# GRU gate biases moved from a split-bf16 matmul into the activation's bias operand; z sigmoid and its product split per channel half; shorter PE warm-up

A Trainium2 kernel in raw Bass, reviewed for correctness before it was run.

## The reference

~~~python
import numpy as np
import jax
import jax.numpy as jnp
def _softmax(x, axis=-1):
    return jax.nn.softmax(x, axis=axis)
def _gelu(x):
    return jax.nn.gelu(x, approximate=True)
def _silu(x):
    return jax.nn.silu(x)
def _sigmoid(x):
    return jax.nn.sigmoid(x)
def _layernorm(x, axis=-1, eps=1e-05):
    m = jnp.mean(x, axis=axis, keepdims=True)
    v = jnp.var(x, axis=axis, keepdims=True)
    return (x - m) / jnp.sqrt(v + eps)
def _scatter_add(tgt, idx, src, axis=0):
    return tgt.at[idx].add(src)
def _segment_sum(src, seg, n):
    return jax.ops.segment_sum(src, seg, n)
kernel_name = 'mk_cond_resid_d1_seqx_r4_8652c8'
def setup_inputs(seed: int=0):
    np.random.seed(seed)
    _w = jnp.asarray
    def _rec_inputs():
        import jax
        import jax.numpy as jnp
        _rk = jax.random.key(seed)
        x = 0.0001044 + 1 * jax.random.normal(jax.random.fold_in(_rk, 1), (32, 256, 256), jnp.float32)
        _lenS = 256 - jax.random.randint(jax.random.fold_in(_rk, 7), (32,), 0, max(1, 256 // 4) + 1, jnp.int32)
        _lenS2 = 256 - jax.random.randint(jax.random.fold_in(_rk, 8), (32,), 0, max(1, 256 // 4) + 1, jnp.int32)
        cond_1024 = 0.00141218 + 0.997886 * jax.random.normal(jax.random.fold_in(_rk, 11), (32, 256), jnp.float32)
        return (x, cond_1024)
    x, cond_1024 = _rec_inputs()
    def _L0_cond_setup():
        import jax, jax.numpy as jnp
        import numpy as np
        B, T, C = (64, 128, 256)
        key = jax.random.key(seed)
        ks = jax.random.split(key, 17)
        s_in = 1.0 / np.sqrt(C)
        def lin(kw, kb, fan_in):
            s = 1.0 / np.sqrt(fan_in)
            W = jax.random.uniform(kw, (C, fan_in), jnp.float32, -s, s)
            b = jax.random.uniform(kb, (C,), jnp.float32, -s, s)
            return (W, b)
        Wxz, bxz = lin(ks[0], ks[1], C)
        Whz, bhz = lin(ks[2], ks[3], C)
        Wxr, bxr = lin(ks[4], ks[5], C)
        Whr, bhr = lin(ks[6], ks[7], C)
        Wxh, bxh = lin(ks[8], ks[9], C)
        Whh, bhh = lin(ks[10], ks[11], C)
        Whq, bhq = lin(ks[12], ks[13], C)
        X = jax.random.normal(ks[14], (B, T, C), jnp.float32)
        h0 = jax.random.normal(ks[15], (B, C), jnp.float32)
        return {'X': X, 'h0': h0, 'Wxz': Wxz, 'bxz': bxz, 'Whz': Whz, 'bhz': bhz, 'Wxr': Wxr, 'bxr': bxr, 'Whr': Whr, 'bhr': bhr, 'Wxh': Wxh, 'bxh': bxh, 'Whh': Whh, 'bhh': bhh, 'Whq': Whq, 'bhq': bhq}
    _L0_cond_all = _L0_cond_setup()
    _L0_cond_in = {k: v for k, v in _L0_cond_all.items() if k in ('Wxz', 'bxz', 'Whz', 'bhz', 'Wxr', 'bxr', 'Whr', 'bhr', 'Wxh', 'bxh', 'Whh', 'bhh', 'Whq', 'bhq')}
    del _L0_cond_all
    return {'x': x, 'cond_1024': cond_1024, 'L0_cond_Wxz': _L0_cond_in['Wxz'], 'L0_cond_bxz': _L0_cond_in['bxz'], 'L0_cond_Whz': _L0_cond_in['Whz'], 'L0_cond_bhz': _L0_cond_in['bhz'], 'L0_cond_Wxr': _L0_cond_in['Wxr'], 'L0_cond_bxr': _L0_cond_in['bxr'], 'L0_cond_Whr': _L0_cond_in['Whr'], 'L0_cond_bhr': _L0_cond_in['bhr'], 'L0_cond_Wxh': _L0_cond_in['Wxh'], 'L0_cond_bxh': _L0_cond_in['bxh'], 'L0_cond_Whh': _L0_cond_in['Whh'], 'L0_cond_bhh': _L0_cond_in['bhh'], 'L0_cond_Whq': _L0_cond_in['Whq'], 'L0_cond_bhq': _L0_cond_in['bhq']}
def reference(x, cond_1024, L0_cond_Wxz, L0_cond_bxz, L0_cond_Whz, L0_cond_bhz, L0_cond_Wxr, L0_cond_bxr, L0_cond_Whr, L0_cond_bhr, L0_cond_Wxh, L0_cond_bxh, L0_cond_Whh, L0_cond_bhh, L0_cond_Whq, L0_cond_bhq):
    import jax
    import jax.numpy as jnp
    def _L0_cond_ref(X, h0, Wxz, bxz, Whz, bhz, Wxr, bxr, Whr, bhr, Wxh, bxh, Whh, bhh, Whq, bhq):
        import jax, jax.numpy as jnp
        import numpy as np
        B, T, C = (64, 128, 256)
        Xz = jnp.einsum('btc,hc->tbh', X, Wxz) + bxz
        Xr = jnp.einsum('btc,hc->tbh', X, Wxr) + bxr
        Xh = jnp.einsum('btc,hc->tbh', X, Wxh) + bxh
        def step(H, xs):
            xz, xr, xh = xs
            Z = jax.nn.sigmoid(xz + H @ Whz.T + bhz)
            R = jax.nn.sigmoid(xr + H @ Whr.T + bhr)
            H_tilda = jnp.tanh(xh + R * H @ Whh.T + bhh)
            H_new = Z * H + (1.0 - Z) * H_tilda
            Y = H_new @ Whq.T + bhq
            return (H_new, Y)
        _, Ys = jax.lax.scan(step, h0, (Xz, Xr, Xh))
        return jnp.transpose(Ys, (1, 0, 2))
    x = x + _L0_cond_ref(x, cond_1024, L0_cond_Wxz, L0_cond_bxz, L0_cond_Whz, L0_cond_bhz, L0_cond_Wxr, L0_cond_bxr, L0_cond_Whr, L0_cond_bhr, L0_cond_Wxh, L0_cond_bxh, L0_cond_Whh, L0_cond_bhh, L0_cond_Whq, L0_cond_bhq)
    return x
_drawn_inputs = setup_inputs
def setup_inputs(seed=0):
    import zlib
    import numpy as np
    out = dict(_drawn_inputs(seed))
    spreads = {}
    factors = {'L0_cond_bxz': 21.65,
     'L0_cond_Whz': 3.845,
     'L0_cond_bhz': 23.279,
     'L0_cond_Wxr': 8.0,
     'L0_cond_bxr': 64.0,
     'L0_cond_Whr': 40.972,
     'L0_cond_bhr': 64.0,
     'L0_cond_bxh': 3.155,
     'L0_cond_bhh': 3.53}
    for name, (base, spread) in spreads.items():
        noise = np.random.default_rng([zlib.crc32(name.encode()), seed]).standard_normal(out[name].shape)
        drawn = base * np.exp(spread * noise) if base else spread * noise
        out[name] = jnp.asarray(drawn.astype(out[name].dtype))
    for name, factor in factors.items():
        out[name] = (out[name] * factor).astype(out[name].dtype)
    return out
~~~

## The kernel before

This version passed the check below.

~~~python
import concourse.bass as bass
from concourse import mybir
from contextlib import ExitStack
B = 32
T = 256
C = 256
P = 128
K = C // P
NQ = P // B
GS = P // B
NG = T // GS
UG = 2
US = UG * GS
NIT = NG // UG
DMA = 16
Z, R, N = range(3)
PARTS = 3
BR = 4
BK = 32 * PARTS
WARM = 140
def gru_kernel(nc, xt, xrows, h0t, wx, whz, whr, whh, whq, bias, bq, halves, out):
    fp32 = mybir.dt.float32
    bf16 = mybir.dt.bfloat16
    ALU = mybir.AluOpType
    ACT = mybir.ActivationFunctionType
    ctx = ExitStack()
    with ctx:
        def sb(name, shape, dt=fp32):
            return ctx.enter_context(nc.sbuf_tensor(name, shape, dt))
        def pb(name):
            return ctx.enter_context(nc.psum_tensor(name, [P, 2 * P * K], fp32))
        def sem(name):
            return ctx.enter_context(nc.semaphore(name))
        wx_sb = sb("wx_sb", [P, 3, K, C])
        whz_sb = sb("whz_sb", [P, K, C])
        whr_sb = sb("whr_sb", [P, K, C])
        whh_sb = sb("whh_sb", [P, K, C])
        whq_sb = sb("whq_sb", [P, K, C])
        b_raw = sb("b_raw", [BR, 3, P])
        b_rest = sb("b_rest", [BR, PARTS - 1, 3, P])
        b_low = sb("b_low", [BR, PARTS, 3, P], bf16)
        b_parts = sb("b_parts", [BK, 3, P], bf16)
        halves_raw = sb("halves_raw", [BK, 2, P])
        halves_sb = sb("halves_sb", [BK, 2, P], bf16)
        bq_sb = sb("bq_sb", [P, C])
        ones_sb = sb("ones_sb", [P, P], bf16)
        xt_sb = sb("xt_sb", [P, UG, K, P])
        xrow_sb = sb("xrow_sb", [P, UG, C])
        orow_sb = sb("orow_sb", [P, UG, C])
        h_sb = sb("h_sb", [P, K, US, B])
        r_sb = sb("r_sb", [P, K, B])
        rh_sb = sb("rh_sb", [P, K, B])
        z_sb = sb("z_sb", [P, K, B])
        zh_sb = sb("zh_sb", [P, K, B])
        c_sb = sb("c_sb", [P, K, B])
        u_sb = sb("u_sb", [P, K, B])
        rc_ps = [[pb(f"rc_ps{p}{o}") for o in range(K)] for p in range(UG)]
        z_ps = [pb(f"z_ps{p}") for p in range(UG)]
        y_ps = pb("y_ps")
        s_wx = sem("s_wx")
        s_wh = sem("s_wh")
        s_b = sem("s_b")
        s_bq = sem("s_bq")
        s_init = sem("s_init")
        s_xt = [sem(f"s_xt{p}") for p in range(UG)]
        s_rows = [sem(f"s_rows{p}") for p in range(UG)]
        s_zero = sem("s_zero")
        s_ones = sem("s_ones")
        s_split = sem("s_split")
        s_bias = sem("s_bias")
        s_xt_used = sem("s_xt_used")
        s_r_ps = [sem(f"s_r_ps{o}") for o in range(K)]
        s_z_ps = sem("s_z_ps")
        s_c_ps = [sem(f"s_c_ps{o}") for o in range(K)]
        s_y_ps = sem("s_y_ps")
        s_r = [sem(f"s_r{o}") for o in range(K)]
        s_z = sem("s_z")
        s_c = [sem(f"s_c{o}") for o in range(K)]
        s_rh = [sem(f"s_rh{k}") for k in range(K)]
        s_u = [sem(f"s_u{k}") for k in range(K)]
        s_h = [sem(f"s_h{k}") for k in range(K)]
        s_xb = sem("s_xb")
        s_y = sem("s_y")
        block = ctx.enter_context(nc.Block())
        def iterations(eng, body):
            body(0, True, False)
            with eng.Fori(1, NIT - 1) as i:
                body(i, False, False)
            body(NIT - 1, False, True)
        @block.sync
        def _(sp):
            sp.dma_start(halves_raw[:], halves).then_inc(s_b, DMA)
            sp.dma_start(xt_sb[:, 0], xt[0]).then_inc(s_xt[0], DMA)
            for gate in (R, N, Z):
                sp.dma_start(wx_sb[:, gate], wx[gate]).then_inc(s_wx, DMA)
            sp.dma_start(whh_sb[:], whh).then_inc(s_wh, DMA)
            sp.dma_start(whq_sb[:], whq).then_inc(s_wh, DMA)
            for p in range(UG):
                sp.dma_start(xrow_sb[:, p], xrows[p]).then_inc(s_rows[p], DMA)
            def body(i, first, last):
                for p in range(UG):
                    g = i * UG + p
                    if not last:
                        sp.wait_ge(s_xt_used, g + 1)
                        sp.dma_start(xt_sb[:, p], xt[g + 2]).then_inc(s_xt[p], DMA)
                    if not (first and p == 0):
                        sp.wait_ge(s_y, g)
                        sp.dma_start(out[g - 1], orow_sb[:, 1 - p]).then_inc(s_rows[1 - p], DMA)
                        if not (last and p == 1):
                            sp.dma_start(xrow_sb[:, 1 - p], xrows[g + 1]).then_inc(s_rows[1 - p], DMA)
            iterations(sp, body)
            sp.wait_ge(s_y, NG)
            sp.dma_start(out[NG - 1], orow_sb[:, 1]).then_inc(s_rows[1], DMA)
            for p in range(UG):
                sp.wait_ge(s_rows[p], DMA * 2 * NIT)
        @block.scalar
        def _(act):
            act.dma_start(b_raw[:], bias).then_inc(s_b, DMA)
            act.dma_start(h_sb[:, :, US - 1], h0t).then_inc(s_init, DMA)
            act.dma_start(whr_sb[:], whr).then_inc(s_wh, DMA)
            act.dma_start(whz_sb[:], whz).then_inc(s_wh, DMA)
            act.dma_start(xt_sb[:, 1], xt[1]).then_inc(s_xt[1], DMA)
            act.dma_start(bq_sb[:], bq).then_inc(s_bq, DMA)
            def body(i, first, last):
                for u in range(US):
                    t = i * US + u
                    p, s = divmod(u, GS)
                    cols = slice(B * s, B * s + B)
                    for o in range(K):
                        act.wait_ge(s_r_ps[o], t + 1)
                        nc.scalar.activation(r_sb[:, o], rc_ps[p][o][:, B * s:B * s + B],
                                             ACT.Sigmoid).then_inc(s_r[o], 1)
                    act.wait_ge(s_z_ps, t + 1)
                    z_in = z_ps[p][:, 0:K * P].rearrange("p (o c) -> p o c", o=K)[:, :, cols]
                    nc.scalar.activation(z_sb[:], z_in, ACT.Sigmoid).then_inc(s_z, 1)
                    for o in range(K):
                        act.wait_ge(s_c_ps[o], t + 1)
                        nc.scalar.activation(c_sb[:, o], rc_ps[p][o][:, P + B * s:P + B * s + B],
                                             ACT.Tanh).then_inc(s_c[o], 1)
            iterations(act, body)
        @block.vector
        def _(dve):
            nc.vector.memset(ones_sb[:], 1.0).then_inc(s_ones, 1)
            nc.vector.memset(b_parts[:], 0.0).then_inc(s_zero, 1)
            dve.wait_ge(s_b, 2 * DMA)
            nc.vector.tensor_copy(halves_sb[:], halves_raw[:]).then_inc(s_bias, 1)
            dve.wait_ge(s_zero, 1)
            rest = b_raw[:]
            for q in range(PARTS):
                nc.vector.tensor_copy(b_low[:, q], rest).then_inc(s_split, 1)
                nc.vector.tensor_copy(b_parts[32 * q:32 * q + BR], rest).then_inc(s_bias, 1)
                if q < PARTS - 1:
                    dve.wait_ge(s_split, 2 * q + 1)
                    nc.vector.tensor_tensor(b_rest[:, q], rest, b_low[:, q],
                                            ALU.subtract).then_inc(s_split, 1)
                    dve.wait_ge(s_split, 2 * q + 2)
                    rest = b_rest[:, q]
            dve.wait_ge(s_init, DMA)
            dve.wait_ge(s_bq, DMA)
            def body(i, first, last):
                for u in range(US):
                    t = i * US + u
                    p, s = divmod(u, GS)
                    g = i * UG + p
                    old = h_sb[:, :, (u - 1) % US]
                    new = h_sb[:, :, u]
                    for k in range(K):
                        dve.wait_ge(s_r[k], t + 1)
                        nc.vector.tensor_tensor(rh_sb[:, k], r_sb[:, k], old[:, k],
                                                ALU.mult).then_inc(s_rh[k], 1)
                    dve.wait_ge(s_z, t + 1)
                    nc.vector.tensor_tensor(zh_sb[:], z_sb[:], old, ALU.mult)
                    for k in range(K):
                        dve.wait_ge(s_c[k], t + 1)
                        nc.vector.scalar_tensor_tensor(u_sb[:, k], z_sb[:, k], 1.0, c_sb[:, k],
                                                       ALU.subtract, ALU.mult,
                                                       reverse0=True).then_inc(s_u[k], 1)
                    for k in range(K):
                        dve.wait_ge(s_u[k], t + 1)
                        nc.vector.tensor_tensor(new[:, k], zh_sb[:, k], u_sb[:, k],
                                                ALU.add).then_inc(s_h[k], 1)
                    if s == GS - 2 and not (first and p == 0):
                        dve.wait_ge(s_rows[1 - p], DMA * (2 * (i - 1 + p) + 1))
                        nc.vector.tensor_tensor(xrow_sb[:, 1 - p], xrow_sb[:, 1 - p], bq_sb[:],
                                                ALU.add).then_inc(s_xb, 1)
                    if s == GS - 1 and not (first and p == 0):
                        dve.wait_ge(s_xb, g)
                        dve.wait_ge(s_y_ps, g)
                        nc.vector.tensor_tensor(orow_sb[:, 1 - p], y_ps[:, 0:C],
                                                xrow_sb[:, 1 - p], ALU.add).then_inc(s_y, 1)
            iterations(dve, body)
            dve.wait_ge(s_rows[1], DMA * (2 * NIT - 1))
            nc.vector.tensor_tensor(xrow_sb[:, 1], xrow_sb[:, 1], bq_sb[:], ALU.add).then_inc(s_xb, 1)
            dve.wait_ge(s_xb, NG)
            dve.wait_ge(s_y_ps, NG)
            nc.vector.tensor_tensor(orow_sb[:, 1], y_ps[:, 0:C], xrow_sb[:, 1], ALU.add).then_inc(s_y, 1)
        @block.tensor
        def _(pe):
            def mm(ps, weights, moving, start=False, **kw):
                return nc.tensor.matmul(ps, weights, moving, start=start, stop=False,
                                        skip_group_check=True, **kw)
            def state_part(ps, col, w, k, o, moving):
                for j in range(NQ):
                    q = slice(B * j, B * j + B)
                    last = mm(ps[q, col:col + B], w[:, k, P * o + B * j:P * o + B * j + B], moving[:, k],
                              tile_position=(0, B * j))
                return last
            def x_part(p, piece):
                bank, rest = divmod(piece, 2 * K)
                half, k = divmod(rest, K)
                ps = z_ps[p] if bank == K else rc_ps[p][bank]
                gate, o = (Z, half) if bank == K else ((R, N)[half], bank)
                if rest == 0:
                    mm(ps[:, 0:2 * P], b_parts[:, bank], halves_sb[:].rearrange("p h c -> p (h c)"),
                       start=True)
                last = mm(ps[:, P * half:P * half + P], wx_sb[:, gate, k, P * o:P * o + P], xt_sb[:, p, k])
                if piece == 6 * K - 1:
                    last.then_inc(s_xt_used, 1)
            def output_part(p, piece):
                half, k = divmod(piece, K)
                n = slice(P * half, P * half + P)
                last = mm(y_ps[:, n], h_sb[:, k, GS * p:GS * p + GS], whq_sb[:, k, n], start=piece == 0)
                if piece == 2 * K - 1:
                    last.then_inc(s_y_ps, 1)
            pe.wait_ge(s_ones, 1)
            for _ in range(WARM):
                mm(y_ps[:, 0:P], ones_sb[:], ones_sb[:], start=True)
            pe.wait_ge(s_bias, 1 + PARTS)
            pe.wait_ge(s_xt[0], DMA)
            pe.wait_ge(s_wx, 3 * DMA)
            for piece in range(6 * K):
                x_part(0, piece)
            pe.wait_ge(s_init, DMA)
            pe.wait_ge(s_wh, 4 * DMA)
            def body(i, first, last):
                for u in range(US):
                    t = i * US + u
                    p, s = divmod(u, GS)
                    g = i * UG + p
                    old = h_sb[:, :, (u - 1) % US]
                    for o in range(K):
                        for k in range(K):
                            if o == 0 and not (first and u == 0):
                                pe.wait_ge(s_h[k], t)
                            r_mm = state_part(rc_ps[p][o], B * s, whr_sb, k, o, old)
                        r_mm.then_inc(s_r_ps[o], 1)
                    for o in range(K):
                        for k in range(K):
                            z_mm = state_part(z_ps[p], P * o + B * s, whz_sb, k, o, old)
                    z_mm.then_inc(s_z_ps, 1)
                    for k in range(K):
                        pe.wait_ge(s_rh[k], t + 1)
                        for o in range(K):
                            if k == 0 and o == 1:
                                pe.wait_ge(s_r[1], t + 1)
                            c_mm = state_part(rc_ps[p][o], P + B * s, whh_sb, k, o, rh_sb)
                            if k == K - 1:
                                c_mm.then_inc(s_c_ps[o], 1)
                    if not (last and p == 1):
                        if s == 0:
                            pe.wait_ge(s_xt[1 - p], DMA * (i + 1 + p))
                        for piece in range(3 * s, 3 * s + 3):
                            x_part(1 - p, piece)
                    if not (first and p == 0):
                        if s == 0 and not (first and p == 1):
                            pe.wait_ge(s_y, g - 1)
                        output_part(1 - p, s)
            iterations(pe, body)
            pe.wait_ge(s_y, NG - 1)
            for k in range(K):
                pe.wait_ge(s_h[k], T)
            for piece in range(2 * K):
                output_part(1, piece)
def kernel(x, cond_1024, L0_cond_Wxz, L0_cond_bxz, L0_cond_Whz, L0_cond_bhz, L0_cond_Wxr, L0_cond_bxr,
           L0_cond_Whr, L0_cond_bhr, L0_cond_Wxh, L0_cond_bxh, L0_cond_Whh, L0_cond_bhh, L0_cond_Whq,
           L0_cond_bhq):
    import numpy as np
    import concourse.bacc as bacc
    from concourse.bass_utils import run_bass_kernel_spmd
    def contraction_first(w):
        return np.asarray(w).T.reshape(K, P, C).transpose(1, 0, 2)
    x = np.asarray(x)
    bx = {Z: L0_cond_bxz, R: L0_cond_bxr, N: L0_cond_bxh}
    bh = {Z: L0_cond_bhz, R: L0_cond_bhr, N: L0_cond_bhh}
    def bias_rows(gate, o):
        return [np.asarray(b[gate]).reshape(K, P)[o] for b in (bx, bh)]
    bias = np.stack([np.stack(bias_rows(R, o) + bias_rows(N, o)) for o in range(K)]
                    + [np.stack(bias_rows(Z, 0) + bias_rows(Z, 1))], axis=1)
    halves = np.zeros((BK, 2, P), np.float32)
    for q in range(PARTS):
        for half in range(2):
            halves[32 * q + 2 * half:32 * q + 2 * half + 2, half] = 1.0
    arrays = {
        "xt": x.transpose(2, 1, 0).reshape(K, P, NG, P).transpose(2, 1, 0, 3),
        "xrows": x.reshape(B, NG, GS, C).transpose(1, 2, 0, 3).reshape(NG, P, C),
        "h0t": np.asarray(cond_1024).T.reshape(K, P, B).transpose(1, 0, 2),
        "wx": np.stack([contraction_first(w) for w in (L0_cond_Wxz, L0_cond_Wxr, L0_cond_Wxh)]),
        "whz": contraction_first(L0_cond_Whz),
        "whr": contraction_first(L0_cond_Whr),
        "whh": contraction_first(L0_cond_Whh),
        "whq": contraction_first(L0_cond_Whq),
        "bias": bias,
        "bq": np.broadcast_to(np.asarray(L0_cond_bhq), (P, C)),
        "halves": halves,
    }
    nc = bacc.Bacc("TRN2", target_bir_lowering=False, num_devices=1)
    args, feed = [], {}
    for name, a in arrays.items():
        a = np.ascontiguousarray(a)
        feed[f"in_{name}_dram"] = a
        args.append(nc.dram_tensor(f"in_{name}_dram", a.shape, mybir.dt.from_np(a.dtype),
                                   kind="ExternalInput").ap())
    args.append(nc.dram_tensor("out_dram", (NG, P, C), mybir.dt.float32, kind="ExternalOutput").ap())
    gru_kernel(nc, *args)
    r = run_bass_kernel_spmd(nc, [feed], core_ids=[0])
    rows = r.results[0]["out_dram"]
    return rows.reshape(NG, GS, B, C).transpose(2, 0, 1, 3).reshape(B, T, C)
~~~

## The change

The kernel runs a 256-step GRU with a residual add. It keeps gate pre-activations in PSUM banks that are filled ahead of time with the input projections. This version drops the three-part bf16 bias matmul that used to open each bank. It adds the two biases of each gate once on VectorE into `b_sb` and passes a `[P, 1]` column as `bias=` to every sigmoid and tanh. The first input-projection matmul of a bank now opens the accumulation, z is evaluated one channel half at a time because each half has its own bias column, and the warm-up loop is cut to 100 matmuls.

~~~diff
--- before.py
+++ after.py
@@ -13,13 +13,10 @@
 US = UG * GS
 NIT = NG // UG
 DMA = 16
 Z, R, N = range(3)
-PARTS = 3
-BR = 4
-BK = 32 * PARTS
-WARM = 140
-def gru_kernel(nc, xt, xrows, h0t, wx, whz, whr, whh, whq, bias, bq, halves, out):
+WARM = 100
+def gru_kernel(nc, xt, xrows, h0t, wx, whz, whr, whh, whq, bx, bh, bq, out):
     fp32 = mybir.dt.float32
     bf16 = mybir.dt.bfloat16
     ALU = mybir.AluOpType
     ACT = mybir.ActivationFunctionType
@@ -35,14 +32,11 @@
         whz_sb = sb("whz_sb", [P, K, C])
         whr_sb = sb("whr_sb", [P, K, C])
         whh_sb = sb("whh_sb", [P, K, C])
         whq_sb = sb("whq_sb", [P, K, C])
-        b_raw = sb("b_raw", [BR, 3, P])
-        b_rest = sb("b_rest", [BR, PARTS - 1, 3, P])
-        b_low = sb("b_low", [BR, PARTS, 3, P], bf16)
-        b_parts = sb("b_parts", [BK, 3, P], bf16)
-        halves_raw = sb("halves_raw", [BK, 2, P])
-        halves_sb = sb("halves_sb", [BK, 2, P], bf16)
+        bx_sb = sb("bx_sb", [P, 3, K])
+        bh_sb = sb("bh_sb", [P, 3, K])
+        b_sb = sb("b_sb", [P, 3, K])
         bq_sb = sb("bq_sb", [P, C])
         ones_sb = sb("ones_sb", [P, P], bf16)
         xt_sb = sb("xt_sb", [P, UG, K, P])
         xrow_sb = sb("xrow_sb", [P, UG, C])
@@ -63,19 +57,17 @@
         s_bq = sem("s_bq")
         s_init = sem("s_init")
         s_xt = [sem(f"s_xt{p}") for p in range(UG)]
         s_rows = [sem(f"s_rows{p}") for p in range(UG)]
-        s_zero = sem("s_zero")
         s_ones = sem("s_ones")
-        s_split = sem("s_split")
         s_bias = sem("s_bias")
         s_xt_used = sem("s_xt_used")
         s_r_ps = [sem(f"s_r_ps{o}") for o in range(K)]
         s_z_ps = sem("s_z_ps")
         s_c_ps = [sem(f"s_c_ps{o}") for o in range(K)]
         s_y_ps = sem("s_y_ps")
         s_r = [sem(f"s_r{o}") for o in range(K)]
-        s_z = sem("s_z")
+        s_z = [sem(f"s_z{o}") for o in range(K)]
         s_c = [sem(f"s_c{o}") for o in range(K)]
         s_rh = [sem(f"s_rh{k}") for k in range(K)]
         s_u = [sem(f"s_u{k}") for k in range(K)]
         s_h = [sem(f"s_h{k}") for k in range(K)]
@@ -88,9 +80,8 @@
                 body(i, False, False)
             body(NIT - 1, False, True)
         @block.sync
         def _(sp):
-            sp.dma_start(halves_raw[:], halves).then_inc(s_b, DMA)
             sp.dma_start(xt_sb[:, 0], xt[0]).then_inc(s_xt[0], DMA)
             for gate in (R, N, Z):
                 sp.dma_start(wx_sb[:, gate], wx[gate]).then_inc(s_wx, DMA)
             sp.dma_start(whh_sb[:], whh).then_inc(s_wh, DMA)
@@ -114,48 +105,38 @@
             for p in range(UG):
                 sp.wait_ge(s_rows[p], DMA * 2 * NIT)
         @block.scalar
         def _(act):
-            act.dma_start(b_raw[:], bias).then_inc(s_b, DMA)
+            act.dma_start(bx_sb[:], bx).then_inc(s_b, DMA)
+            act.dma_start(bh_sb[:], bh).then_inc(s_b, DMA)
             act.dma_start(h_sb[:, :, US - 1], h0t).then_inc(s_init, DMA)
             act.dma_start(whr_sb[:], whr).then_inc(s_wh, DMA)
             act.dma_start(whz_sb[:], whz).then_inc(s_wh, DMA)
             act.dma_start(xt_sb[:, 1], xt[1]).then_inc(s_xt[1], DMA)
             act.dma_start(bq_sb[:], bq).then_inc(s_bq, DMA)
+            act.wait_ge(s_bias, 1)
             def body(i, first, last):
                 for u in range(US):
                     t = i * US + u
                     p, s = divmod(u, GS)
-                    cols = slice(B * s, B * s + B)
                     for o in range(K):
                         act.wait_ge(s_r_ps[o], t + 1)
                         nc.scalar.activation(r_sb[:, o], rc_ps[p][o][:, B * s:B * s + B],
-                                             ACT.Sigmoid).then_inc(s_r[o], 1)
+                                             ACT.Sigmoid, bias=b_sb[:, R, o:o + 1]).then_inc(s_r[o], 1)
                     act.wait_ge(s_z_ps, t + 1)
-                    z_in = z_ps[p][:, 0:K * P].rearrange("p (o c) -> p o c", o=K)[:, :, cols]
-                    nc.scalar.activation(z_sb[:], z_in, ACT.Sigmoid).then_inc(s_z, 1)
+                    for o in range(K):
+                        nc.scalar.activation(z_sb[:, o], z_ps[p][:, P * o + B * s:P * o + B * s + B],
+                                             ACT.Sigmoid, bias=b_sb[:, Z, o:o + 1]).then_inc(s_z[o], 1)
                     for o in range(K):
                         act.wait_ge(s_c_ps[o], t + 1)
                         nc.scalar.activation(c_sb[:, o], rc_ps[p][o][:, P + B * s:P + B * s + B],
-                                             ACT.Tanh).then_inc(s_c[o], 1)
+                                             ACT.Tanh, bias=b_sb[:, N, o:o + 1]).then_inc(s_c[o], 1)
             iterations(act, body)
         @block.vector
         def _(dve):
             nc.vector.memset(ones_sb[:], 1.0).then_inc(s_ones, 1)
-            nc.vector.memset(b_parts[:], 0.0).then_inc(s_zero, 1)
             dve.wait_ge(s_b, 2 * DMA)
-            nc.vector.tensor_copy(halves_sb[:], halves_raw[:]).then_inc(s_bias, 1)
-            dve.wait_ge(s_zero, 1)
-            rest = b_raw[:]
-            for q in range(PARTS):
-                nc.vector.tensor_copy(b_low[:, q], rest).then_inc(s_split, 1)
-                nc.vector.tensor_copy(b_parts[32 * q:32 * q + BR], rest).then_inc(s_bias, 1)
-                if q < PARTS - 1:
-                    dve.wait_ge(s_split, 2 * q + 1)
-                    nc.vector.tensor_tensor(b_rest[:, q], rest, b_low[:, q],
-                                            ALU.subtract).then_inc(s_split, 1)
-                    dve.wait_ge(s_split, 2 * q + 2)
-                    rest = b_rest[:, q]
+            nc.vector.tensor_tensor(b_sb[:], bx_sb[:], bh_sb[:], ALU.add).then_inc(s_bias, 1)
             dve.wait_ge(s_init, DMA)
             dve.wait_ge(s_bq, DMA)
             def body(i, first, last):
                 for u in range(US):
@@ -167,10 +148,11 @@
                     for k in range(K):
                         dve.wait_ge(s_r[k], t + 1)
                         nc.vector.tensor_tensor(rh_sb[:, k], r_sb[:, k], old[:, k],
                                                 ALU.mult).then_inc(s_rh[k], 1)
-                    dve.wait_ge(s_z, t + 1)
-                    nc.vector.tensor_tensor(zh_sb[:], z_sb[:], old, ALU.mult)
+                    for k in range(K):
+                        dve.wait_ge(s_z[k], t + 1)
+                        nc.vector.tensor_tensor(zh_sb[:, k], z_sb[:, k], old[:, k], ALU.mult)
                     for k in range(K):
                         dve.wait_ge(s_c[k], t + 1)
                         nc.vector.scalar_tensor_tensor(u_sb[:, k], z_sb[:, k], 1.0, c_sb[:, k],
                                                        ALU.subtract, ALU.mult,
@@ -209,12 +191,10 @@
                 bank, rest = divmod(piece, 2 * K)
                 half, k = divmod(rest, K)
                 ps = z_ps[p] if bank == K else rc_ps[p][bank]
                 gate, o = (Z, half) if bank == K else ((R, N)[half], bank)
-                if rest == 0:
-                    mm(ps[:, 0:2 * P], b_parts[:, bank], halves_sb[:].rearrange("p h c -> p (h c)"),
-                       start=True)
-                last = mm(ps[:, P * half:P * half + P], wx_sb[:, gate, k, P * o:P * o + P], xt_sb[:, p, k])
+                last = mm(ps[:, P * half:P * half + P], wx_sb[:, gate, k, P * o:P * o + P], xt_sb[:, p, k],
+                          start=rest == 0)
                 if piece == 6 * K - 1:
                     last.then_inc(s_xt_used, 1)
             def output_part(p, piece):
                 half, k = divmod(piece, K)
@@ -224,9 +204,8 @@
                     last.then_inc(s_y_ps, 1)
             pe.wait_ge(s_ones, 1)
             for _ in range(WARM):
                 mm(y_ps[:, 0:P], ones_sb[:], ones_sb[:], start=True)
-            pe.wait_ge(s_bias, 1 + PARTS)
             pe.wait_ge(s_xt[0], DMA)
             pe.wait_ge(s_wx, 3 * DMA)
             for piece in range(6 * K):
                 x_part(0, piece)
@@ -279,18 +258,10 @@
     from concourse.bass_utils import run_bass_kernel_spmd
     def contraction_first(w):
         return np.asarray(w).T.reshape(K, P, C).transpose(1, 0, 2)
     x = np.asarray(x)
-    bx = {Z: L0_cond_bxz, R: L0_cond_bxr, N: L0_cond_bxh}
-    bh = {Z: L0_cond_bhz, R: L0_cond_bhr, N: L0_cond_bhh}
-    def bias_rows(gate, o):
-        return [np.asarray(b[gate]).reshape(K, P)[o] for b in (bx, bh)]
-    bias = np.stack([np.stack(bias_rows(R, o) + bias_rows(N, o)) for o in range(K)]
-                    + [np.stack(bias_rows(Z, 0) + bias_rows(Z, 1))], axis=1)
-    halves = np.zeros((BK, 2, P), np.float32)
-    for q in range(PARTS):
-        for half in range(2):
-            halves[32 * q + 2 * half:32 * q + 2 * half + 2, half] = 1.0
+    def gate_biases(*b):
+        return np.stack([np.asarray(v) for v in b]).reshape(3, K, P).transpose(2, 0, 1)
     arrays = {
         "xt": x.transpose(2, 1, 0).reshape(K, P, NG, P).transpose(2, 1, 0, 3),
         "xrows": x.reshape(B, NG, GS, C).transpose(1, 2, 0, 3).reshape(NG, P, C),
         "h0t": np.asarray(cond_1024).T.reshape(K, P, B).transpose(1, 0, 2),
@@ -298,11 +269,11 @@
         "whz": contraction_first(L0_cond_Whz),
         "whr": contraction_first(L0_cond_Whr),
         "whh": contraction_first(L0_cond_Whh),
         "whq": contraction_first(L0_cond_Whq),
-        "bias": bias,
+        "bx": gate_biases(L0_cond_bxz, L0_cond_bxr, L0_cond_bxh),
+        "bh": gate_biases(L0_cond_bhz, L0_cond_bhr, L0_cond_bhh),
         "bq": np.broadcast_to(np.asarray(L0_cond_bhq), (P, C)),
-        "halves": halves,
     }
     nc = bacc.Bacc("TRN2", target_bir_lowering=False, num_devices=1)
     args, feed = [], {}
     for name, a in arrays.items():
~~~

## The check

The check is the build for the chip, then a run in the instruction-level simulator with its race detector on. The run must end, and the outputs must be finite and agree with the reference within bounds. The ways it can end:

A. it passes
B. a data race: two accesses to the same memory (SBUF, PSUM or DRAM) that nothing orders, a PSUM bank conflict among them
C. a semaphore race: a wait that different increments can meet, or an increment or clear that is not ordered with a wait and can change what the wait sees
D. deadlock or hang: instructions wait on each other for ever, whether the build finds the cycle, the simulator stops, or the run times out
E. NaN or inf turns up in an output or on the way
F. wrong values: finite, but they differ from the reference by more than the check allows
G. a read of memory that was never written or still holds another tile's data, or an access out of bounds
H. the build refuses the kernel: no space, an operand or instruction that the hardware rules do not allow, or a check of the builder such as low-precision accumulation
I. the chip stops the program with an error

## The review, before the run

**Opening of the PSUM banks (least trusted place).** The old opening matmul covered columns 0:256 with `start=True`. The new one is `start=rest==0` on `ps[:, 0:128]` only, so columns 128:256 get their first write at `rest == 2` with `start=False`.
- This needs the start to clear the written-bits of the whole 2 KiB bank, as the Trainium skill's PSUM page states for every quadrant written. The opening output spans all 128 partitions, so all four quadrants are cleared.
- On first use the second half holds NaN with clear bits, so it is overwritten. On later trips, stale sums are overwritten the same way.
- The unchanged `output_part` already relies on this: `start=piece == 0` writes half 0, and half 1 follows without start, in fp32, once per group. The warm-up writes only `y_ps[:, 0:P]`. That version passed.
- Pieces 0, 4 and 8 open `rc_ps[.][0]`, `rc_ps[.][1]` and `z_ps[.]`. All 12 pieces finish before that parity's first `state_part`, so no start falls inside an open group of its own bank.

**Bank reuse against ACT.** Piece 0 on parity `1-p` is issued after `pe.wait_ge(s_h[k], t)` for both k. `s_h[k]` follows `s_u[k]`, which follows `s_c[k]`, so the tanh reads of the previous step are over. Both z reads are over too, because DVE waits for `s_z[0]` and `s_z[1]` before either u operation. PE next writes `z_ps[p]` only after the same waits. During the z reads, PE writes only `rc_ps`, the other parity's banks and `y_ps`. The r/c sharing of `rc_ps[p][o]` is still guarded by `s_rh[0]` and by `s_r[1]` for `o == 1`.

**z_sb and zh_sb.**
- Each `s_z[o]` rises once per step and is awaited at `t + 1`, ending at 256 increments for 256 waits.
- ACT overwrites `z_sb` only after `s_r_ps` of the next step, which needs both `s_h`, and those come after the zh and u reads.
- The zh operations carry no increment, as before. Both precede `u[0]` in DVE order, and each add waits on `s_u[k]`, so the read of `zh_sb` stays ordered by the same argument as the earlier version.

**Bias path.**
- Two ACT-queue DMAs raise `s_b` to 32, and `dve.wait_ge(s_b, 2 * DMA)` needs the full sum.
- One add raises `s_bias`. `act.wait_ge(s_bias, 1)` precedes the first activation, and `b_sb` is never written again.
- ACT issues those DMAs before it waits, so there is no cycle. PE no longer reads any bias, so dropping its wait is safe.

**Layout.** `gate_biases` stacks z, r, h, matching `Z, R, N = range(3)`. `reshape(3, K, P).transpose(2, 0, 1)` puts channel `o*P + p` at `[p, gate, o]`, the channel placement used by the weight slices `P * o:P * o + P`. `b_sb[:, R, o:o + 1]` is `[128, 1]` fp32, a legal pointer bias.

**Host arguments.** The dictionary order xt … whq, bx, bh, bq, then out, matches the signature. No leftover use of `cols`, `PARTS`, `BR`, `BK`, `halves` or `s_split` remains.

**Numerics.** ACT computes func(in + bias) in fp32. For the candidate, `R * H @ Whh.T` parses as `(R*H) @ Whh.T`, so both biases add outside the product and one sum is right. Rounding changes only at fp32 level. The recurrence could amplify it, but no more than it did before.

**Space and builder.** Seven banks are used as before. SBUF use falls, and the semaphore count falls by one. All operands start at partition 0.

**DMA loops.** The xt, xrow and out counts are untouched. `WARM` affects only timing.

Chances: A 93%, B 2%, C 0.5%, D 0.5%, E 1%, F 1.5%, G 0.5%, H 0.9%, I 0.1%.

Forecast: A

## The result

The version passed the check.

## Why

The version passed, so the changed orderings and layouts hold as run. No version with a piece left out is shown, so which line carries which guarantee is read from the code. Each slip named below is not run.

**Opening a bank.** `start=rest==0` now sits on a matmul that writes `ps[:, 0:128]`. Columns 128:256 are first written at `rest == 2` with start false. This is right because a start clears the written-bits of the whole 2 KiB bank in every quadrant it writes, as the Trainium skill's page "PSUM — Partial Sum Buffer" states. That output covers all 128 partitions.

The second half is therefore overwritten, both on first use and over the stale sums of an earlier group. The earlier passing version already used this pattern in `output_part`, with `start=piece == 0` and the other half left without a start.

Starting each half separately, at rest 0 and 2, would clear the bits of columns 0:128 after their projection was complete. The next `state_part` there would then overwrite the projection instead of adding to it. On a chip, dropping the start altogether would add new projections to old sums when a bank is used again.

**When a bank is reopened.** Pieces `3 * s` to `3 * s + 2` over four values of `s` make 12, so the other parity's three banks are filled within one group. Except in the first group, where the other parity's banks have not been used yet, the first piece follows `pe.wait_ge(s_h[k], t)` for both halves. `s_h` comes after `s_u`, `s_u` after `s_c`, and on DVE the u operations come after the waits on both `s_z`. All reads of the old contents are over by then.

**The split z.** ACT raises `s_z[o]` once per half and step. DVE waits with `dve.wait_ge(s_z[k], t + 1)` before reading `z_sb[:, k]`. Keeping the old whole-tile product behind `s_z[0]` alone could have read half 1 before ACT had written it. The next overwrite of `z_sb` waits for `s_z_ps`, which needs both `s_h`, so the reads are finished.

**zh_sb.** The two products carry no increment. Both precede u[0] in DVE order, and each add follows `dve.wait_ge(s_u[k], t + 1)`. The earlier version relied on the same order.

**The bias.** The two loads bring `s_b` to 32, and `dve.wait_ge(s_b, 2 * DMA)` needs the full sum. `act.wait_ge(s_bias, 1)` stands before the first activation, and `b_sb` is written once. Without that wait ACT could read `b_sb` before the add. PE no longer reads any bias, so its removed wait protected nothing that remains.

**Layout and arithmetic.** The stack order z, r, h matches `Z, R, N = range(3)`. The transpose puts channel `o*P + p` at `[p, gate, o]`, which agrees with the weight slices. Swapping z and r would have given finite wrong values. The reference adds both biases outside the product, so one sum is enough.

**Not settled.** The output shows agreement within bounds but not the margin. Nothing shows whether the kernel became faster; the shorter warm-up bears on time alone, while the additional activation and product per step bear on time as well as on the order treated above.

## On a chip

A simulator pass leaves the numbers on silicon open. The bank-wide clear that the new opening needs is stated as measured on trn2 in the PSUM page, so that part has support beyond the simulator. No chip run is shown.

## The review in hindsight

The forecast was right, with 93% on A. The deciding step was to single out the narrowed start as "least trusted place" and settle it twice: by the bank-wide clear, and by noting that "The unchanged `output_part` already relies on this". The second point ties the rule to a version that had passed.

It also followed the release of `z_ps` through `s_z`, `s_u` and `s_h`. What a split semaphore could have broken is the product's read of `z_sb[:, k]` before ACT had written it.

Two statements are thinner than the rest. "All 12 pieces finish before that parity's first `state_part`" is stated without its line; `range(3 * s, 3 * s + 3)` over `s` from 0 to 3 shows it, and `for piece in range(6 * K)` ahead of the loop for parity 0's first group. "All operands start at partition 0" holds for the changed instructions but not for the unchanged `state_part`, whose outputs `ps[q, ...]` start at partition `B * j`.

## What to carry to other kernels

When a change narrows the matmul that opens a PSUM bank, list every column range and quadrant in the bank and find its first write. On trn2 one start clears the bits of the whole bank in the quadrants it writes, so a range in those quadrants whose first write comes after it needs no start of its own. A second start while a sum in those quadrants is unfinished makes the next matmul onto that sum overwrite it instead of adding. When one instruction is split into halves with their own semaphores, follow each half to the last reader and check that the release of the buffer still waits for both. When a bias moves from one engine to another, move its wait to the new reader.
